# A change to a kernel

A Trainium2 kernel in raw Bass. Each change is traced through the code before it is run; then its result is given, and at the end why.

## The inputs

From the reference program:

~~~python
kernel_name = 'mk_seq_preln_d1_jaxref_r8_72e79f'
~~~

The reference program's inputs, by name, type and shape:

~~~text
L0_attn_x: float32 [2, 1024, 128]
L0_attn_W_attn: float32 [128, 384]
L0_attn_b_attn: float32 [384]
L0_attn_W_proj: float32 [128, 128]
L0_attn_b_proj: float32 [128]
L0_ffn_Wg: float32 [8, 128]
L0_ffn_W1: float32 [8, 512, 128]
L0_ffn_b1: float32 [8, 512]
L0_ffn_Wo: float32 [128, 256]
L0_ffn_bo: float32 [128]
~~~

## The kernel

This version passes the check below. Parts that the changes do not touch are left out, as marked.

~~~python
import concourse.bass as bass
from concourse import mybir
from contextlib import ExitStack
F32 = mybir.dt.float32
F32R = mybir.dt.float32r
U32 = mybir.dt.uint32
ALU = mybir.AluOpType
ACT = mybir.ActivationFunctionType
AX = mybir.AxisListType
P = 128
B, T, C = 2, 1024, 128
H, DH = 16, 8
WIN, POOLED, LEVELS = 64, 8, 4
NB = T // WIN
GH = 4
NG = H // GH
UNITS = B * NG
LK = LEVELS * POOLED
GK = GH * (LK - POOLED)
TT = T // P
SLOTS = 3
HR = GH * DH
VC = HR + GH
SR = SLOTS * HR
E, HID = 8, 256
TOPK = 2
LN_EPS, GATE_EPS = 1e-5, 1e-9
QSCALE = 1.0 / float(DH) ** 0.5
PAD = WIN
C_IDENT = 0
C_BAND = C_IDENT + P
C_POOLM = C_BAND + WIN
POOLC = sum(P // (POOLED << l) for l in range(LEVELS))
C_VMASK = C_POOLM + POOLC
C_DEN = C_VMASK + HR
C_IOTA = C_DEN + GH
C_HEAD = C_IOTA + E
C_BARRED = C_HEAD + GH
C_COLS = C_BARRED + WIN
def shape_constants(np):
    c = np.zeros((P, C_COLS), np.float32)
    c[:, C_IDENT:C_IDENT + P] = np.eye(P)
    key, qry = np.arange(P)[:, None], np.arange(WIN)[None, :]
    c[:, C_BAND:C_BAND + WIN] = np.where((key > qry) & (key <= qry + WIN), np.finfo(np.float32).max, 0.0)
    c[:, C_BARRED:C_BARRED + WIN] = np.where((key > qry) & (key <= qry + WIN), 0.0, -2.0 ** 127)
    weight = POOLED * 2.0 ** ((np.arange(P) % LK) // POOLED)
    at = C_POOLM
    for l in range(LEVELS):
        n = POOLED << l
        for i in range(P // n):
            c[i * n:(i + 1) * n, at] = 1.0 / n
            at += 1
    for j in range(GH):
        c[j * LK:(j + 1) * LK, C_VMASK + j * DH:C_VMASK + (j + 1) * DH] = weight[:LK, None]
        c[j * LK:(j + 1) * LK, C_DEN + j] = weight[:LK]
    c[:, C_IOTA:C_IOTA + E] = np.arange(E)
    for r in range(SR + 2 * GH):
        c[r, C_HEAD + r % GH] = 1.0
    return c
def weights_by_input(np, inputs):
    def paired(w, bias):
        rows = np.array(w, np.float32)
        rows[C - 1] = bias
        last = np.array(np.broadcast_to(w[C - 1], w.shape), np.float32)
        last[C - 1] = 0.0
        return rows, last
    def by_row(w):
        w = np.array(w, np.float32)
        for t in range(2):
            part = w[..., t * C:(t + 1) * C]
            part[...] = part.reshape(part.shape[:-1] + (NG, GH, DH)).swapaxes(-1, -3).reshape(part.shape).copy()
        return w
    wqkv, wqkv_last = paired(by_row(inputs["L0_attn_W_attn"]), by_row(inputs["L0_attn_b_attn"]))
    w1, w1_last = paired(np.asarray(inputs["L0_ffn_W1"]).transpose(2, 0, 1).reshape(C, E * 2 * HID), np.asarray(inputs["L0_ffn_b1"]).reshape(-1))
    wg, wg_last = paired(np.asarray(inputs["L0_ffn_Wg"]).T, 0.0)
    wo = np.asarray(inputs["L0_ffn_Wo"]).T.reshape(2, P, C).transpose(1, 0, 2)
    return {
        "x": inputs["L0_attn_x"], "wqkv": np.stack([wqkv, wqkv_last], 1), "w_proj": inputs["L0_attn_W_proj"], "b_proj": inputs["L0_attn_b_proj"],
        "wg": np.stack([wg, wg_last], 1), "w1": np.stack([w1.reshape(C, E, 2 * HID), w1_last.reshape(C, E, 2 * HID)], 2), "wo": wo,
        "b_o": inputs["L0_ffn_bo"], "shape_constants": shape_constants(np),
    }
GENERAL = {"xT", "pl", "qd", "kd", "k0", "qk", "kp", "v", "pv", "guard", "shiftT", "shiftR", "proj", "x2T", "gatelog", "hidT", "y"}
ACT_LAST = {"v", "hidT", "shiftR"}
ACT_FIRST = {"xT", "qk", "kp", "x2T", "qd", "kd", "k0"}
APART = {"k0"}
LAG = 3
GUARD_AT = [4, 3, 2, 2, 2, 2, 2]
DIRECT = [0, 1, 2, 4]
HEADS_BY_DVE = [("heads", u, j) for u in DIRECT for j in (2, 3)]
SPU = 2 + NB // 2
def schedule():
    s = [("stat", 0, 0), ("stat", 0, 1), ("apply", 0, 0), ("apply", 0, 1), ("xT", 0, 0), ("pl", 0), ("xT", 0, 1)]
    s += [("qd", 0), ("kd", 0), ("qd", 1), *[("heads", 0, j) for j in range(GH)], ("k0", 0), ("k0", 1)]
    s += [("guard", 0, 0), ("guard", 0, 1), ("shift", 0), ("keys lo", 0), ("keys lo", 1), ("qk", 0, 0, 0), ("qk", 0, 0, 1)]
    s += [("shiftR", 0), ("shiftR", 1), ("shift load", 0)]
    unmasked, local, norms = [], [], []
    def mask():
        s.append(("mask",) + unmasked.pop(0))
    def attend():
        u, k = local.pop(0)
        s.append(("out", u, k))
        if k % 4 == 1:
            s.extend(norms)
            norms.clear()
        if k % 4 == 3:
            norms.append(("values", u, k // 4))
        if k == NB // 2 - 1:
            norms.append(("norm", u))
    beside = {
        0: {0: [("v", 0, 0)], 1: [("v", 0, 1), ("kd", 1)], 2: [*[("heads", 1, j) for j in range(GH)], ("pv", 0, 0)], 3: [("pv", 0, 1)],
            4: [("qk", 0, 1, 0)], 5: [("qk", 0, 1, 1), ("pv", 0, 2)], 6: [("kp", 0)], 7: [("pv", 0, 3)]},
        1: {0: [("kd", 2)], 1: [("stat", 1, 0)], 2: [("heads", 2, j) for j in range(GH)], 4: [("stat", 1, 1)], 5: [("apply", 1, 0)],
            7: [("apply", 1, 1)], 8: [("xT", 1, 0)], 9: [("pl", 1)]},
        2: {0: [("xT", 1, 1)], 1: [("kp", 1)], 3: [("qk", 1, 0, 0)], 4: [("qk", 1, 0, 1)], 5: [("kd", 4)], 6: [("qk", 1, 1, 0)],
            7: [("heads", 4, j) for j in range(GH)], 8: [("qk", 1, 1, 1)]},
        3: {0: [("pv", 1, 0)], 1: [("pv", 1, 1)], 3: [("pv", 1, 2)], 5: [("pv", 1, 3)], 7: [("v", 1, 0)], 9: [("v", 1, 1)]},
        5: {0: [("rden", 0)], 6: [("spread", 0, 0)], 7: [("spread", 0, 1), ("proj", 0, 0)], 8: [("proj", 0, 1)], 9: [("stat2", 0, 0)]},
        6: {0: [("stat2", 0, 1)], 1: [("apply2", 0, 0)], 3: [("apply2", 0, 1)], 4: [("x2T", 0, 0)], 8: [("gate weights",), ("x2T", 0, 1)]},
        7: {0: [("gatelog", 0, 0)], 3: [("gatelog", 0, 1)], 4: [("gatelog", 0, 2)], 5: [("gatelog", 0, 3)],
            6: [("gate", 0, 0), ("gate", 0, 1)], 8: [("gate", 0, 2)]},
    }
    for i, (u, at) in enumerate([(4, 6), (4, 8), (5, 6), (5, 8), (6, 5), (6, 7), (7, 0), (7, 1)]):
        beside.setdefault(u, {}).setdefault(at, []).append(("w1", i))
    for u in range(UNITS):
        for i in range(SPU):
            s.append(("score", u, i))
            if unmasked:
                mask()
# ... lines 129 to 149 left out
    beside = {
        (0, 4): [("rden", 1)], (2, 4): [("spread", 1, 0), ("spread", 1, 1)], (3, 1): [("proj", 1, 0)],
        (3, 3): [("stat2", 1, 0)], (3, 5): [("proj", 1, 1)], (4, 2): [("stat2", 1, 1)], (4, 6): [("apply2", 1, 0)],
        (4, 7): [("apply2", 1, 1)], (5, 2): [("x2T", 1, 0)], (5, 4): [("x2T", 1, 1)], (6, 0): [("gatelog", 1, 0)],
        (6, 1): [("gatelog", 1, 1)], (6, 2): [("gatelog", 1, 2), ("gatelog", 1, 3), ("gate", 1, 0), ("gate", 1, 1)],
        (6, 5): [("gate", 1, 2)], (7, 7): [("gate", 1, 3)],
# ... lines 156 to 165 left out
SCHEDULE = schedule()
GEN = [s for s in SCHEDULE if s[0] in GENERAL]
GEN_AT = {s: n for n, s in enumerate(GEN)}
GEN_FIRST = [5, 6, 7, 0, 1, 2, 4, 5, 6, 7, 2, 1, 6, 7]
GEN_BANK = GEN_FIRST + [5 + n % 3 for n in range(len(GEN) - len(GEN_FIRST))]
GEN_PREV = [max([m for m in range(n) if GEN_BANK[m] == GEN_BANK[n]], default=None) for n in range(len(GEN))]
GEN_LAST = {b: max(n for n in range(len(GEN_FIRST)) if GEN_FIRST[n] == b) for b in (0, 1, 2, 4)}
SCORE_BANKS = 3
HID_BANKS = 5
P_RING = 5
SIG_RING, TMP_RING = 3, 5
LAST_BY_PE = 2
LAST_EXPERTS = [(B * TT - 1, e) for e in range(E - LAST_BY_PE, E)]
STAGES = 2
BARRED_BY_PE = (2, 5)
IDLE = {("xT", 0, 0): 22, ("guard", 0, 0): 4, ("score", 0, 0): 2}
IDLE_POOLING = 4
LN_TILES = TT // 2
def build(nc, x_d, wqkv_d, wproj_d, bproj_d, wg_d, w1_d, wo_d, bo_d, const_d, out_d):
    ctx = ExitStack()
    with ctx:
        def sb(name, shape, dt=F32):
            return ctx.enter_context(nc.sbuf_tensor(name, shape, dt))
        def sem(name):
            return ctx.enter_context(nc.semaphore(name))
# ... lines 191 to 196 left out
        denom = sb("denom", [P, T])
        wqkv = sb("wqkv_sb", [P, 2, 3 * C])[:, :, :]
        wqkv_parts = sb("wqkv_parts", [P, 2, 3 * C], F32R)
        wqkv_hi, wqkv_lo = (wqkv_parts[:, n, :] for n in range(2))
        w3_hi = sb("w3_hi", [P, 2, SLOTS, HR], F32R)
        w3_lo = sb("w3_lo", [P, 2, SLOTS, HR], F32R)
        wk3 = sb("wk3", [P, NG - 1, SLOTS, HR])
        w3 = wqkv[:, 0, 0:2 * C].rearrange("p (t r g) -> p t r g", t=2, g=NG)[:, :, :, 0].unsqueeze(2).broadcast_to([P, 2, SLOTS, HR])
        dcomp = sb("dcomp", [P, P])
        stage = denom[WIN:WIN + VC, :]
        q_dram = [nc.dram_tensor(f"q_rows{b}", (SLOTS * P, T), F32).ap() for b in range(B)]
        k_dram = [nc.dram_tensor(f"k_rows{b}", (2 * P, T), F32).ap() for b in range(B)]
        r_dram = [nc.dram_tensor(f"r_rows{b}", (H, T), F32).ap() for b in range(B)]
        p_dram = [nc.dram_tensor(f"p_rows{b}", (SLOTS * P, NB * LK), F32).ap() for b in range(B)]
        wproj = sb("wproj", [P, C])
        bproj_b = sb("bproj_b", [P, C])
        bo_b = sb("bo_b", [P, C])
        xT_hi = sb("xT_hi", [P, PAD + T], F32R)
        xT_lo = sb("xT_lo", [P, PAD + T], F32R)
        xpool = sb("xpool", [P, NB + LEVELS, LEVELS, POOLED])
        arena = sb("arena", [P, 4, T], F32R)
        q_hi, q_lo, k_hi, k_lo = (arena[:, n, :] for n in range(4))
        kpool = sb("kpool", [P, 2, NB * LK], F32R)
        kpool_hi, kpool_lo = kpool[:, 0, :], kpool[:, 1, :]
# ... lines 221 to 228 left out
        pkm = [sb(f"pkm{i}", [P, NB, GH, LK], F32R) for i in range(2)]
# ... lines 230 to 248 left out
        x2T = [(xT_hi, xT_lo), (kst[0], kst[1])]
# ... lines 250 to 261 left out
        hidT = [r.rearrange("p (a q) -> p a q", a=2) for r in ring[SIG_RING + TMP_RING + 2:]]
# ... lines 263 to 270 left out
        bank = [ctx.enter_context(nc.psum_tensor(f"bank{i}", [P, 512], F32)) for i in range(8)]
        def gen_bank(step):
            return bank[GEN_BANK[GEN_AT[step]]]
        x_in = [sem(f"x_in{b}") for b in range(3)]
# ... lines 275 to 281 left out
        wqkv_whole, wqkv_high = sem("wqkv_whole"), sem("wqkv_high")
# ... lines 283 to 286 left out
        gen_full = sem("gen_full")
        gen_hi = sem("gen_hi")
        gen_dve = sem("gen_dve")
# ... lines 290 to 294 left out
        qst_in = [sem(f"qst_in{i}") for i in range(2)]
        kst_in = [sem(f"kst_in{i}") for i in range(2)]
        qmk_in = [sem(f"qmk_in{i}") for i in range(2)]
        pkm_ready = sem("pkm_ready")
        shift_in = [sem(f"shift_in{i}") for i in range(2)]
        shift_heads_in = [sem(f"shift_heads_in{i}") for i in range(2)]
        pkm_in = [sem(f"pkm_in{i}") for i in range(2)]
        q_spilled, k_spilled, p_spilled = ([sem(f"{n}_spilled{b}") for b in range(B)] for n in ("q", "k", "p"))
        value_in = sem("value_in")
        score_full, exp_done, out_done, norm_done, vaug_ready = (sem(n) for n in ("score_full", "exp_done", "out_done", "norm_done", "vaug_ready"))
        spread_done, r_spilled = sem("spread_done"), sem("r_spilled")
        w1_whole, w1_high, w1_ready = sem("w1_whole"), sem("w1_high"), sem("w1_ready")
        wg_ready = sem("wg_ready")
        gsub_ready, gexp_ready = sem("gsub_ready"), sem("gexp_ready")
# ... lines 309 to 311 left out
        def wait_gen_done(eng, step):
            before = GEN[:GEN_AT[step] + 1]
            if step[0] in APART:
                eng.wait_ge(k0_done, sum(s[0] in APART for s in before))
            elif step[0] in ACT_LAST:
                eng.wait_ge(gen_act, sum(s[0] in ACT_LAST for s in before))
            else:
                eng.wait_ge(gen_dve, sum(s[0] not in ACT_LAST and s[0] not in APART for s in before))
        def barred_by_pe(lo):
            return lo % (NB // 2) in BARRED_BY_PE
        def wait_prob(eng, lo):
            if barred_by_pe(lo):
                eng.wait_ge(exp_done, lo // (NB // 2) * SPU + 2 + lo % (NB // 2) + 1)
            else:
                eng.wait_ge(mask_done, sum(not barred_by_pe(k) for k in range(lo + 1)))
        def wait_gen_full(eng, step):
            eng.wait_ge(gen_full, GEN_AT[step] + 1)
        def wait_gen_hi(eng, step):
            eng.wait_ge(gen_hi, sum(s[0] in ACT_FIRST for s in GEN[:GEN_AT[step] + 1]))
        def wait_unit_loads(eng, u, *sems):
            for pair, counts in sems:
                eng.wait_ge(pair[u % 2], 16 * sum(counts[u % 2:u + 1:2]))
        def head_columns(eng, u, j):
            wait_gen_done(eng, ("kd", u))
            if u >= 2:
                eng.wait_ge(score_full, (u - 2) * SPU + 2)
            out = pkm[u % 2][0:SR, :, j, :]
            src = pks[:, :].bitcast(F32).rearrange("p (c k) -> p c k", k=LK)
            mine = const[0:SR, C_HEAD + j:C_HEAD + j + 1]
            if ("heads", u, j) in HEADS_BY_DVE:
                eng.tensor_scalar(out, src, mine, None, ALU.mult).then_inc(pkm_ready, 1)
            else:
                eng.activation(out, src, ACT.Copy, scale=mine).then_inc(pkm_ready, 1)
        QST, KST, QMK = (qst_in, [0, 3, 3, 3, 3, 1, 1, 1]), (kst_in, [0, 3, 3, 3, 2, 2, 2, 2]), (qmk_in, [GH] * UNITS)
        SHIFT, SHIFT_HEADS = (shift_in, [0] + [1] * (UNITS - 1)), (shift_heads_in, [1] * UNITS)
        PKM = (pkm_in, [0 if u in DIRECT else GH for u in range(UNITS)])
        block = ctx.enter_context(nc.Block())
        @block.sync
        def _(sp):
            xv = x_d.rearrange("b (t p) c -> b p t c", p=P)
            sp.dma_start(xres[:, 0:TT // 2, :], xv[0, :, 0:TT // 2, :]).then_inc(x_in[0], 16)
            sp.dma_start(xres[:, TT // 2:TT, :], xv[0, :, TT // 2:TT, :]).then_inc(x_in[1], 16)
# ... lines 354 to 360 left out
            def move(dst, src):
                return sp.dma_start(dst.bitcast(F32), src.bitcast(F32))
            def load_w1(n):
                if n >= STAGES:
                    sp.wait_ge(w1_ready, n - STAGES + 1)
                sp.dma_start(w1_stage[n % STAGES][:, :, :], w1_d[:, n]).then_inc(w1_in[n % STAGES], 16)
            def spill(dst, src, loaded):
                move(dst, src).then_inc(loaded, 16)
            def spill_queries(b):
                wait_gen_done(sp, ("qk", b, 0, 1))
                spill(q_dram[b][0:P, :], q_hi, q_spilled[b])
                spill(q_dram[b][P:SLOTS * P, :].rearrange("(n p) t -> p n t", n=2), arena[:, 0:2, :], q_spilled[b])
            def spill_keys(b):
                wait_gen_done(sp, ("qk", b, 1, 1))
                spill(k_dram[b].rearrange("(n p) t -> p n t", n=2), arena[:, 2:4, :], k_spilled[b])
            def spill_pooled(b):
                wait_gen_done(sp, ("kp", b))
                spill(p_dram[b][2 * P:SLOTS * P, :], kpool_hi, p_spilled[b])
                spill(p_dram[b][0:2 * P, :].rearrange("(n p) t -> p n t", n=2), kpool[:, :, :], p_spilled[b])
            def load_queries(u):
                b, g, s = u // NG, u % NG, u % 2
                if u >= 2:
                    sp.wait_ge(score_full, (u - 2) * SPU + 2)
                    if u < 7:
                        wait_unit_loads(sp, u - 2, QMK)
                if u <= NG:
                    wait_gen_done(sp, ("qk", b, 0, 1))
                    for n, src in enumerate((q_hi, q_hi, q_lo)):
                        move(qst[s][n * HR:(n + 1) * HR, :], src[g:P:NG, :]).then_inc(qst_in[s], 16)
                    return
                sp.wait_ge(q_spilled[b], 32)
                sp.dma_start(qst[s][0:SR, :].bitcast(F32), q_dram[b][g:SLOTS * P:NG, :]).then_inc(qst_in[s], 16)
            def load_pooled(u):
                b, g, s = u // NG, u % NG, u % 2
                sp.wait_ge(p_spilled[b], 32)
                sp.wait_ge(score_full, (u - 2) * SPU + 2)
                for j in range(GH):
                    sp.dma_start(pkm[s][j:SR:GH, :, j, :].bitcast(F32),
                                 p_dram[b][GH * j + g:SLOTS * P:GH * NG, :].rearrange("r (c k) -> r c k", k=LK)).then_inc(pkm_in[s], 16)
            def load_keys(u):
                b, g, s = u // NG, u % NG, u % 2
                if u >= 2:
                    sp.wait_ge(score_full, (u - 1) * SPU)
                if u < NG:
                    wait_gen_done(sp, ("qk", 0, 1, 1))
                    for n, src in enumerate((k_hi, k_lo, k_hi)):
                        move(kst[s][n * HR:(n + 1) * HR, PAD:], src[g:P:NG, :]).then_inc(kst_in[s], 16)
                    return
                sp.wait_ge(k_spilled[b], 16)
                sp.dma_start(kst[s][0:2 * HR, PAD:].bitcast(F32), k_dram[b][g:2 * P:NG, :]).then_inc(kst_in[s], 16)
                sp.dma_start(kst[s][2 * HR:SR, PAD:].bitcast(F32), k_dram[b][g:P:NG, :]).then_inc(kst_in[s], 16)
            def load_head_queries(u):
                b, g, s = u // NG, u % NG, u % 2
                if u == 0:
                    wait_gen_done(sp, ("qd", 1))
                    sp.wait_ge(queries_blank, 1)
                elif u <= NG:
                    wait_unit_loads(sp, u, QST)
                    if u == 1:
                        sp.wait_ge(blank_act, 3)
                for j in range(GH):
                    if u <= NG:
                        move(qmk[s][j:SR:GH, j, :], qst[s][j:SR:GH, :]).then_inc(qmk_in[s], 16)
                    else:
                        sp.dma_start(qmk[s][j:SR:GH, j, :].bitcast(F32), q_dram[b][GH * j + g:SLOTS * P:GH * NG, :]).then_inc(qmk_in[s], 16)
            def gather_outputs(u):
                g = u % NG
                rows = slice(g * HR, (g + 1) * HR)
                sp.wait_ge(norm_done, u + 1)
                if u == NG:
                    wait_gen_full(sp, ("proj", 0, 1))
                    sp.wait_ge(rden_in, 16)
                sp.dma_start(dcomp[rows, :], stage[HR:VC, :]).then_inc(den_in, 16)
                sp.dma_start(attT[rows, :], stage[0:HR, :]).then_inc(value_in, 16)
            def load_reciprocals(b):
                sp.wait_ge(rden_ready, b + 1)
                if b:
                    sp.wait_ge(spread_done, 2)
                else:
                    sp.wait_ge(out_done, 8 * NG)
                sp.dma_start(r_dram[b], dcomp[:, :]).then_inc(r_spilled, 16)
                sp.wait_ge(r_spilled, 16 * (b + 1))
                sp.dma_start(rden, r_dram[b].unsqueeze(1).broadcast_to([H, DH, T])).then_inc(rden_in, 16)
            load_head_queries(0)
            load_queries(1)
            load_head_queries(1)
            load_keys(1)
            load_queries(2)
            spill_pooled(0)
            for u in range(1, UNITS):
                if u + 1 < UNITS:
                    load_keys(u + 1)
                    load_head_queries(u + 1)
                if u == NG - 2:
                    gather_outputs(u - 1)
                    spill_pooled(1)
                    load_queries(u + 2)
                    spill_queries(1)
                    spill_keys(1)
                    continue
                if u == NG + 1:
                    load_reciprocals(0)
                if u + 2 < UNITS:
                    load_queries(u + 2)
                    if u + 2 not in DIRECT:
                        load_pooled(u + 2)
                if u == NG:
                    gather_outputs(u - 1)
                if NG - 1 <= u < UNITS - 1:
                    for n in range(2):
                        load_w1(2 * (u - NG + 1) + n)
                if u < UNITS - 1 and u != NG:
# ... lines 473 to 482 left out
        def _(gp):
            steps = [0]
            def then(ins):
                steps[0] += 1
                ins.then_inc(pool_step, 1)
                gp.wait_ge(pool_step, steps[0])
            then(gp.memset(nhalf[:, :], -0.5))
            def rstd_of(n):
                cols = slice(LN_TILES * (n % 2), LN_TILES * (n % 2 + 1))
                gp.wait_ge(veps_ready, n + 1)
                gp.tensor_tensor(rstd[:, cols], veps[:, cols], nhalf[:, cols], ALU.pow).then_inc(rstd_ready, 1)
                if n >= 2 * B:
                    gp.wait_ge(rstd_ready, n + 1)
                    then(gp.tensor_tensor(nmr[:, cols], mv[:, cols, 0], rstd[:, cols], ALU.mult))
                    gp.tensor_scalar(nmr[:, cols], nmr[:, cols], -1.0, None, ALU.mult).then_inc(nmr_ready, 1)
            def add_bproj(b):
                gp.wait_ge(xn_ready, 2 * (b + 1))
                gp.wait_ge(late_in, 80)
                gp.tensor_tensor(xres[:, b * TT:(b + 1) * TT, :], xres[:, b * TT:(b + 1) * TT, :],
                                 bproj_b[:, :].unsqueeze(1).broadcast_to([P, TT, C]), ALU.add).then_inc(xb_ready, 1)
            def values_of(hu):
                u, h = hu // 2, hu % 2
                b, g = u // NG, u % NG
                if hu >= 2:
                    gp.wait_ge(out_done, 4 * (hu - 1))
                half = NB // 2
                for j in range(GH):
                    c0 = (g * GH + j) * DH
                    ins = gp.tensor_copy(vaug[hu % 2][:, :, j, j * DH:(j + 1) * DH], vwin[:, h * half:(h + 1) * half, c0:c0 + DH])
                ins.then_inc(vaug_ready, 1)
            def blank_queries(i):
                gp.memset(qmk[i][:, :, :].bitcast(F32), 0.0).then_inc(queries_blank, 1)
            def low_wqkv():
                gp.wait_ge(wqkv_high, 2)
                gp.wait_ge(xn_ready, 2)
                gp.tensor_tensor(w3_lo[:, :, :, :], w3, w3_hi[:, :, :, :].bitcast(F32), ALU.subtract).then_inc(wqkv_ready, 1)
                gp.tensor_tensor(wqkv_lo[:, :], wqkv[:, 0, :], wqkv_hi[:, :].bitcast(F32), ALU.subtract).then_inc(wqkv_ready, 1)
            def constants():
                gp.wait_ge(const_in, 16)
                gp.tensor_copy(ident_r[:, :], ident)
                gp.tensor_copy(bar, const[:, C_BARRED:C_BARRED + WIN]).then_inc(bar_ready, 1)
                for b in range(B):
                    ins = gp.tensor_copy(vpool[b][:, :, :, HR:VC].rearrange("p c g d -> p (c g) d"),
                                         const[:, C_DEN:C_DEN + GH].unsqueeze(1).broadcast_to([P, NB * NG, GH]))
                then(ins)
                for i in range(2):
                    gp.tensor_copy(pkm[i][SR:SR + 2 * GH, :, :, :],
                                   const[SR:SR + 2 * GH, C_HEAD:C_HEAD + GH].unsqueeze(1).unsqueeze(3).broadcast_to([2 * GH, NB, GH, LK])).then_inc(heads_ready, 1)
                    gp.wait_ge(heads_ready, i + 1)
            def half_windows(b, n):
                wait_gen_done(gp, ("v", b, n))
                k = 4 if n == 0 else 3
                if n == 0 and b:
                    gp.wait_ge(vaug_ready, UNITS)
                    gp.wait_ge(xb_ready, 1)
                    gp.wait_ge(rstd_ready, 2 * B)
                elif b == 0 and n:
                    gp.wait_ge(vaug_ready, 1)
                then(gp.tensor_copy(vwin[WIN:P, 8 * n:8 * n + 7:2, :], vwin[0:WIN, 8 * n + 1:8 * n + 8:2, :]))
                then(gp.tensor_copy(vwin[0:WIN, 8 * n + 2:8 * n + 2 * k + 1:2, :], vwin[WIN:P, 8 * n + 1:8 * n + 2 * k:2, :]))
            def whole_wqkv():
                gp.wait_ge(wqkv_in, 16)
                gp.tensor_tensor(wqkv[:, 0, :], wqkv[:, 0, :], wqkv[:, 1, :], ALU.subtract).then_inc(wqkv_whole, 1)
# ... lines 546 to 559 left out
            def whole_w1(n):
                st = w1_stage[n % STAGES]
                gp.wait_ge(w1_in[n % STAGES], 16 * (n // STAGES + 1))
                gp.tensor_tensor(st[:, 0, :], st[:, 0, :], st[:, 1, :], ALU.subtract).then_inc(w1_whole, 1)
            adds = 0
            for step in SCHEDULE:
# ... lines 566 to 591 left out
        def _(act):
            act.dma_start(wqkv, wqkv_d).then_inc(wqkv_in, 16)
            act.wait_ge(zeros_ready, 1)
            def blank_values(i):
                act.activation(vaug[i][:, :, :, :].rearrange("p c j d -> p (c j d)"), zeros[:, 0:1].broadcast_to([P, NB // 2 * GH * VC]),
                               ACT.Copy).then_inc(blank_act, 1)
            for i in range(2):
                blank_values(i)
            act.wait_ge(wqkv_whole, 1)
            act.activation(wqkv_hi[:, :], wqkv[:, 0, :], ACT.Copy).then_inc(wqkv_high, 1)
            act.activation(w3_hi[:, :, :, :], w3, ACT.Copy).then_inc(wqkv_high, 1)
            act.activation(wk3[:, :, :, :], wqkv[:, 0, C:2 * C].rearrange("p (r g) -> p g r", g=NG)[:, 0:NG - 1, :].unsqueeze(2)
                           .broadcast_to([P, NG - 1, SLOTS, HR]), ACT.Copy).then_inc(wqkv_high, 1)
            act.activation(qmk[1][:, :, :], zeros[:, 0:1].unsqueeze(2).broadcast_to([P, GH, T]), ACT.Copy).then_inc(blank_act, 1)
            sc = lo = hn = 0
            for step in SCHEDULE:
                kind = step[0]
                if kind == "xT":
                    _, b, n = step
                    wait_gen_full(act, step)
                    act.activation(xT_hi[:, PAD + 512 * n:PAD + 512 * (n + 1)], gen_bank(step)[:, :], ACT.Copy).then_inc(gen_hi, 1)
                elif kind == "qk":
                    _, b, t, n = step
# ... lines 615 to 618 left out
                    act.activation(arena[:, 2 * t, 512 * n:512 * (n + 1)], gen_bank(step)[:, :], ACT.Copy,
                                   scale=(QSCALE, 1.0)[t]).then_inc(gen_hi, 1)
                elif kind == "qd":
                    n = step[1]
                    wait_gen_full(act, step)
                    act.activation(qst[0][0:SR, 512 * n:512 * (n + 1)], gen_bank(step)[0:SR, :], ACT.Copy, scale=QSCALE).then_inc(gen_hi, 1)
                elif kind == "k0":
                    n = step[1]
                    wait_gen_full(act, step)
                    act.activation(kst[0][0:SR, PAD + 512 * n:PAD + 512 * (n + 1)], gen_bank(step)[0:SR, :], ACT.Copy).then_inc(gen_hi, 1)
                elif kind == "kd":
                    u = step[1]
                    wait_gen_full(act, step)
                    if u:
                        act.wait_ge(pkm_ready, GH * DIRECT.index(u))
                    act.activation(pks[:, :], gen_bank(step)[0:SR, :], ACT.Copy).then_inc(gen_hi, 1)
                elif kind == "shiftR":
                    h = step[1]
                    wait_gen_full(act, step)
                    act.activation(qst[0][SR:SR + 2 * GH, 512 * h:512 * (h + 1)], gen_bank(step)[SR:SR + 2 * GH, :], ACT.Copy).then_inc(gen_act, 1)
                elif kind == "shift load":
                    u = step[1]
                    s = u % 2
                    if u == 0:
                        wait_gen_done(act, ("shiftR", 1))
                        act.wait_ge(queries_blank, 1)
                        act.dma_start(qmk[0][SR:SR + 2, :, :].bitcast(F32),
                                      qst[0][SR:SR + 2 * GH, :].bitcast(F32)).then_inc(shift_heads_in[0], 16)
                    else:
                        wait_gen_done(act, ("shiftT", u))
                        if u == 1:
                            act.wait_ge(blank_act, 3)
                        if u == 2:
                            wait_unit_loads(act, 0, SHIFT_HEADS)
                        act.dma_start(qst[s][SR:SR + 2 * GH, :].bitcast(F32), nshiftT[:, :].bitcast(F32)).then_inc(shift_in[s], 16)
                        act.dma_start(qmk[s][SR:SR + 2, :, :].bitcast(F32), nshiftT[:, :].bitcast(F32)).then_inc(shift_heads_in[s], 16)
                elif kind == "kp":
                    b = step[1]
                    wait_gen_full(act, step)
                    if b:
                        act.wait_ge(p_spilled[0], 32)
                    act.activation(kpool_hi, gen_bank(step)[:, :], ACT.Copy).then_inc(gen_hi, 1)
                elif kind == "v":
                    _, b, n = step
                    wait_gen_full(act, step)
                    if b:
                        act.wait_ge(vaug_ready, UNITS)
                    full = gen_bank(step)[:, :].rearrange("p (w c) -> p w c", w=4)
                    act.activation(vwin[:, 8 * n + 1:8 * n + 8:2, :], full, ACT.Copy).then_inc(gen_act, 1)
                elif kind == "w1":
                    n = step[1]
                    act.wait_ge(w1_whole, n + 1)
                    if n == 0:
                        act.wait_ge(p_spilled[1], 32)
                    elif n == 4:
                        act.wait_ge(pkm_ready, GH * len(DIRECT))
                    act.activation(w1T_hi[n], w1_stage[n % STAGES][:, 0, :], ACT.Copy).then_inc(w1_high, 1)
                elif kind == "x2T":
                    _, b, n = step
                    wait_gen_full(act, step)
                    act.activation(x2T[b][0][:, PAD + 512 * n:PAD + 512 * (n + 1)], gen_bank(step)[:, :], ACT.Copy).then_inc(gen_hi, 1)
                elif kind == "apply2":
                    _, b, n = step
# ... lines 682 to 689 left out
                elif kind == "score":
                    _, u, i = step
                    act.wait_ge(score_full, sc + 1)
                    if i < 2:
                        if u >= 2:
# ... lines 695 to 718 left out
                elif kind == "hidden":
                    act.wait_ge(hid_full, hn + 1)
                    if hn == 0:
                        act.wait_ge(out_done, 8 * UNITS)
                    if hn >= SIG_RING:
                        act.wait_ge(hid_done, hn - SIG_RING + 1)
# ... lines 725 to 734 left out
        def _(dve):
            steps = [0]
            def then(ins):
                steps[0] += 1
                ins.then_inc(dve_step, 1)
                dve.wait_ge(dve_step, steps[0])
# ... lines 741 to 755 left out
            def normalise(tiles):
                o = LN_TILES * (lns[1] % 2)
                lns[1] += 1
                dve.wait_ge(rstd_ready, lns[1])
                for i, t in enumerate(tiles):
                    ins = dve.tensor_scalar(xnorm[:, t, 0:C - 1], xres[:, t, 0:C - 1], mv[:, o + i, 0:1], rstd[:, o + i:o + i + 1], ALU.subtract, ALU.mult)
                return ins
            def tiles_of(b, n):
                return range(b * TT + 4 * n, b * TT + 4 * n + 4)
# ... lines 765 to 805 left out
            for step in SCHEDULE:
                kind = step[0]
                if kind in GENERAL and kind not in ACT_LAST and kind not in APART:
                    bk = gen_bank(step)
                    (wait_gen_hi if kind in ACT_FIRST else wait_gen_full)(dve, step)
                if kind == "stat":
                    _, b, n = step
                    dve.wait_ge(x_in[n if b == 0 else 2], 16)
                    statistics(tiles_of(b, n))
                elif kind == "apply":
                    normalise(tiles_of(*step[1:])).then_inc(xn_ready, 1)
                elif kind == "xT":
                    _, b, n = step
                    cols = slice(PAD + 512 * n, PAD + 512 * (n + 1))
                    dve.tensor_tensor(xT_lo[:, cols], bk[:, :], xT_hi[:, cols].bitcast(F32), ALU.subtract).then_inc(gen_dve, 1)
                elif kind == "pl":
                    sums = bk[:, 0:TT * POOLC].rearrange("p (t n) -> p t n", n=POOLC)
# ... lines 823 to 829 left out
                    dve.tensor_copy(xpool[:, 8:NB, 3, :].rearrange("p r (t two) -> p r t two", two=2),
                                    sums[:, 0:4, 28:30].unsqueeze(1).broadcast_to([P, 8, 4, 2])).then_inc(gen_dve, 1)
                elif kind == "qd":
                    n = step[1]
                    cols = slice(512 * n, 512 * (n + 1))
                    low = slice(2 * HR, SR)
                    dve.scalar_tensor_tensor(qst[0][low, cols], bk[low, :], QSCALE, qst[0][low, cols].bitcast(F32), ALU.mult, ALU.subtract)\
                       .then_inc(gen_dve, 1)
                elif kind == "kd":
                    low = slice(HR, 2 * HR)
                    dve.tensor_tensor(pks[low, :], bk[low, :], pks[low, :].bitcast(F32), ALU.subtract).then_inc(gen_dve, 1)
                elif kind == "keys lo":
                    n = step[1]
                    cols = slice(PAD + 512 * n, PAD + 512 * (n + 1))
                    low = slice(HR, 2 * HR)
                    wait_gen_hi(dve, ("k0", n))
                    dve.tensor_tensor(kst[0][low, cols], gen_bank(("k0", n))[low, :], kst[0][low, cols].bitcast(F32), ALU.subtract)\
                       .then_inc(k0_done, 1)
                elif kind == "qk":
                    _, b, t, n = step
                    cols = slice(512 * n, 512 * (n + 1))
                    dve.scalar_tensor_tensor(arena[:, 2 * t + 1, cols], bk[:, :], (QSCALE, 1.0)[t],
                                             arena[:, 2 * t, cols].bitcast(F32), ALU.mult, ALU.subtract).then_inc(gen_dve, 1)
                elif kind == "kp":
                    dve.tensor_tensor(kpool_lo, bk[:, :], kpool_hi.bitcast(F32), ALU.subtract).then_inc(gen_dve, 1)
                elif kind == "pv":
                    _, b, m = step
                    dve.tensor_tensor(vpool[b][:, 4 * m:4 * m + 4, :, 0:HR].rearrange("p c g (j d) -> p (c g) j d", j=GH),
                                      bk[:, 0:4 * HR].rearrange("p (n d) -> p n d", d=DH).unsqueeze(2).broadcast_to([P, 4 * NG, GH, DH]),
                                      const[:, C_VMASK:C_VMASK + HR].rearrange("p (j d) -> p j d", j=GH).unsqueeze(1)
                                      .broadcast_to([P, 4 * NG, GH, DH]), ALU.mult).then_inc(gen_dve, 1)
                elif kind == "guard":
                    _, u, m = step
                    if u and m == 0:
                        dve.wait_ge(shift_ready, u)
                        wait_gen_full(dve, ("shiftT", u - 1) if u > 1 else ("shiftR", 1))
                    dve.tensor_reduce(nshift[:, :, :].rearrange("p j i -> p i j")[:, 4 * m:4 * m + 4, :],
                                      bk[:, 0:4 * GK].rearrange("p (i j k) -> p i j k", i=4, j=GH), AX.X, ALU.max, negate=True).then_inc(gen_dve, 1)
                elif kind == "shift":
                    u = step[1]
                    wait_gen_done(dve, ("guard", u, 1))
                    then(dve.tensor_copy(nshift_parts[:, 0, :, :], nshift[:, :, :]))
                    dve.tensor_tensor(nshift_parts[:, 1, :, :], nshift[:, :, :], nshift_parts[:, 0, :, :].bitcast(F32), ALU.subtract)\
                       .then_inc(shift_ready, 1)
                elif kind == "shiftT":
                    u = step[1]
                    if u > 1:
                        wait_unit_loads(dve, u - 1, SHIFT, SHIFT_HEADS)
                    dve.tensor_copy(nshiftT[:, :], bk[0:2 * GH * TT, 0:P]).then_inc(gen_dve, 1)
                elif step in HEADS_BY_DVE:
                    head_columns(dve, *step[1:])
                elif kind == "mask":
                    _, u, k = step
                    if not barred_by_pe(lo):
                        dve.wait_ge(exp_done, u * SPU + 2 + k + 1)
                        tile = prob[lo % P_RING][:, :, :, :].rearrange("p c j q -> p (c j) q")
                        dve.tensor_tensor(tile, tile, band.unsqueeze(1).broadcast_to([P, 2 * GH, WIN]), ALU.min).then_inc(mask_done, 1)
                    lo += 1
                elif kind == "rden":
# ... lines 889 to 896 left out
                elif kind == "proj":
# ... lines 898 to 900 left out
                    dve.tensor_tensor(xres[:, tiles, :], xres[:, tiles, :], bk[:, :].rearrange("p (t c) -> p t c", t=4), ALU.add)\
                       .then_inc(gen_dve, 1)
                elif kind == "stat2":
                    _, b, n = step
# ... lines 905 to 952 left out
        def _(pe):
            def split3(out, lhs, rhs, start=True, stop=True):
                pe.matmul(out, lhs[0], rhs[0], start=start, stop=False)
                pe.matmul(out, lhs[0], rhs[1], start=False, stop=False)
                return pe.matmul(out, lhs[1], rhs[0], start=False, stop=stop)
# ... lines 958 to 960 left out
            for step in SCHEDULE:
# ... lines 962 to 986 left out
                elif kind == "qd" or kind == "k0":
                    n, t = step[1], int(kind == "k0")
                    pe.wait_ge(wqkv_ready, 1)
                    wait_gen_done(pe, ("xT", 0, n))
                    cols = slice(PAD + 512 * n, PAD + 512 * (n + 1))
                    ins = split3(bk[0:SR, :], tuple(w[:, t, :, :].rearrange("p n r -> p (n r)") for w in (w3_hi, w3_lo)), (xT_hi[:, cols], xT_lo[:, cols]))
                elif kind == "kd":
                    u = step[1]
                    pe.wait_ge(wqkv_high, 3)
                    wait_gen_done(pe, ("pl", u // NG))
                    ins = pe.matmul(bk[0:SR, :], wk3[:, u % NG, :, :].rearrange("p n r -> p (n r)"), xpool[:, 0:NB, :, :].rearrange("p c l k -> p (c l k)"), start=True, stop=True)
                elif kind == "qk":
                    _, b, t, n = step
                    pe.wait_ge(wqkv_ready, 2)
                    wait_gen_done(pe, ("xT", b, n))
                    cols = slice(PAD + 512 * n, PAD + 512 * (n + 1))
                    ins = split3(bk[:, :], (wq, wk)[t], (xT_hi[:, cols], xT_lo[:, cols]))
                elif kind == "kp":
                    wait_gen_done(pe, ("pl", step[1]))
                    ins = pe.matmul(bk[:, :], wqkv[:, 0, C:2 * C], xpool[:, 0:NB, :, :].rearrange("p c l k -> p (c l k)"), start=True, stop=True)
                elif kind == "v":
                    _, b, n = step
                    wait_gen_done(pe, ("xT", b, n))
                    for i in range(4):
                        t = 4 * n + i
                        rows = slice(PAD + t * P, PAD + (t + 1) * P)
                        out = bk[:, i * C:(i + 1) * C]
                        ins = split3(out, (xT_hi[:, rows], xT_lo[:, rows]), wv)
                elif kind == "pv":
                    _, b, m = step
                    wait_gen_done(pe, ("pl", b))
                    for i in range(4):
                        keys = xpool[:, 4 * m + i, :, :].rearrange("p l k -> p (l k)")
# ... lines 1020 to 1022 left out
                elif kind == "guard":
                    _, u, m = step
                    if u == 0:
                        wait_gen_done(pe, ("qd", 1))
                    else:
                        wait_unit_loads(pe, u, QST)
                    if u in DIRECT:
                        pe.wait_ge(pkm_ready, GH * (DIRECT.index(u) + 1))
                    else:
                        wait_unit_loads(pe, u, PKM)
                    for i in range(4):
                        t = 4 * m + i
                        ins = pe.matmul(bk[:, i * GK:(i + 1) * GK], qst[u % 2][0:SR, t * P:(t + 1) * P],
                                        pkm[u % 2][0:SR, 2 * t, :, POOLED:LK], start=True, stop=True)
                elif kind == "shiftR":
                    pe.wait_ge(shift_ready, 1)
# ... lines 1039 to 1056 left out
                elif kind == "gatelog":
                    _, b, n = step
                    wait_gen_done(pe, ("x2T", b, 1))
                    pe.wait_ge(wg_ready, 1)
                    for t in (2 * n, 2 * n + 1):
# ... lines 1062 to 1078 left out
                elif kind == "y":
                    t = step[1]
                    wait_gen_done(pe, ("hidT", t))
                    if t == 0:
                        pe.wait_ge(late_in, 80)
# ... lines 1084 to 1164 left out
def kernel(**inputs):
# ... lines 1166 to 1170 left out
    for name, a in weights_by_input(np, inputs).items():
        arrays[name] = np.ascontiguousarray(a)
        args.append(nc.dram_tensor(name, arrays[name].shape, mybir.dt.from_np(arrays[name].dtype), kind="ExternalInput").ap())
    args.append(nc.dram_tensor("out", (B, T, C), F32, kind="ExternalOutput").ap())
# ... lines 1175 to 1178 left out
~~~

## The check

Each version is built for the chip and then run in the instruction-level simulator with its race detector on. The run must end, and the outputs must be finite and agree with the reference within bounds. A version can fail by a data race, a semaphore race, a deadlock, NaN or inf, wrong values, a read of memory that it has not written, or a refusal by the build. The simulator fills memory that was never written with NaN and refuses most reads of bytes that still belong to an earlier tile.

## Change 1, to the kernel above

~~~diff
--- before.py
+++ after.py
@@ -79,14 +79,13 @@
         "wg": np.stack([wg, wg_last], 1), "w1": np.stack([w1.reshape(C, E, 2 * HID), w1_last.reshape(C, E, 2 * HID)], 2), "wo": wo,
         "b_o": inputs["L0_ffn_bo"], "shape_constants": shape_constants(np),
     }
-GENERAL = {"xT", "pl", "qd", "kd", "k0", "qk", "kp", "v", "pv", "guard", "shiftT", "shiftR", "proj", "x2T", "gatelog", "hidT", "y"}
+GENERAL = {"xT", "pl", "qd", "kd", "k0", "qk", "v", "pv", "guard", "shiftT", "shiftR", "proj", "x2T", "gatelog", "hidT", "y"}
 ACT_LAST = {"v", "hidT", "shiftR"}
-ACT_FIRST = {"xT", "qk", "kp", "x2T", "qd", "kd", "k0"}
+ACT_FIRST = {"xT", "qk", "x2T", "qd", "kd", "k0"}
 APART = {"k0"}
 LAG = 3
-GUARD_AT = [4, 3, 2, 2, 2, 2, 2]
-DIRECT = [0, 1, 2, 4]
-HEADS_BY_DVE = [("heads", u, j) for u in DIRECT for j in (2, 3)]
+GUARD_AT = [4, 3, 4, 3, 3, 3, 3]
+HEADS_BY_DVE = [("heads", u, j) for u in range(UNITS) for j in (2, 3)]
 SPU = 2 + NB // 2
 def schedule():
     s = [("stat", 0, 0), ("stat", 0, 1), ("apply", 0, 0), ("apply", 0, 1), ("xT", 0, 0), ("pl", 0), ("xT", 0, 1)]
@@ -108,18 +107,20 @@
             norms.append(("norm", u))
     beside = {
         0: {0: [("v", 0, 0)], 1: [("v", 0, 1), ("kd", 1)], 2: [*[("heads", 1, j) for j in range(GH)], ("pv", 0, 0)], 3: [("pv", 0, 1)],
-            4: [("qk", 0, 1, 0)], 5: [("qk", 0, 1, 1), ("pv", 0, 2)], 6: [("kp", 0)], 7: [("pv", 0, 3)]},
-        1: {0: [("kd", 2)], 1: [("stat", 1, 0)], 2: [("heads", 2, j) for j in range(GH)], 4: [("stat", 1, 1)], 5: [("apply", 1, 0)],
+            4: [("qk", 0, 1, 0)], 5: [("qk", 0, 1, 1), ("pv", 0, 2)], 7: [("pv", 0, 3)]},
+        1: {1: [("stat", 1, 0)], 4: [("stat", 1, 1)], 5: [("apply", 1, 0)],
             7: [("apply", 1, 1)], 8: [("xT", 1, 0)], 9: [("pl", 1)]},
-        2: {0: [("xT", 1, 1)], 1: [("kp", 1)], 3: [("qk", 1, 0, 0)], 4: [("qk", 1, 0, 1)], 5: [("kd", 4)], 6: [("qk", 1, 1, 0)],
-            7: [("heads", 4, j) for j in range(GH)], 8: [("qk", 1, 1, 1)]},
+        2: {0: [("xT", 1, 1)], 3: [("qk", 1, 0, 0)], 4: [("qk", 1, 0, 1)], 6: [("qk", 1, 1, 0)], 8: [("qk", 1, 1, 1)]},
         3: {0: [("pv", 1, 0)], 1: [("pv", 1, 1)], 3: [("pv", 1, 2)], 5: [("pv", 1, 3)], 7: [("v", 1, 0)], 9: [("v", 1, 1)]},
         5: {0: [("rden", 0)], 6: [("spread", 0, 0)], 7: [("spread", 0, 1), ("proj", 0, 0)], 8: [("proj", 0, 1)], 9: [("stat2", 0, 0)]},
         6: {0: [("stat2", 0, 1)], 1: [("apply2", 0, 0)], 3: [("apply2", 0, 1)], 4: [("x2T", 0, 0)], 8: [("gate weights",), ("x2T", 0, 1)]},
         7: {0: [("gatelog", 0, 0)], 3: [("gatelog", 0, 1)], 4: [("gatelog", 0, 2)], 5: [("gatelog", 0, 3)],
             6: [("gate", 0, 0), ("gate", 0, 1)], 8: [("gate", 0, 2)]},
     }
-    for i, (u, at) in enumerate([(4, 6), (4, 8), (5, 6), (5, 8), (6, 5), (6, 7), (7, 0), (7, 1)]):
+    for u in range(2, UNITS):
+        beside.setdefault(u - 1, {}).setdefault(0, []).append(("kd", u))
+        beside[u - 1].setdefault(2, []).extend(("heads", u, j) for j in range(GH))
+    for i, (u, at) in enumerate([(4, 6), (4, 8), (5, 7), (5, 9), (6, 5), (6, 7), (7, 0), (7, 1)]):
         beside.setdefault(u, {}).setdefault(at, []).append(("w1", i))
     for u in range(UNITS):
         for i in range(SPU):
@@ -200,14 +201,13 @@
         wqkv_hi, wqkv_lo = (wqkv_parts[:, n, :] for n in range(2))
         w3_hi = sb("w3_hi", [P, 2, SLOTS, HR], F32R)
         w3_lo = sb("w3_lo", [P, 2, SLOTS, HR], F32R)
-        wk3 = sb("wk3", [P, NG - 1, SLOTS, HR])
+        wk3 = sb("wk3", [P, NG, SLOTS, HR])
         w3 = wqkv[:, 0, 0:2 * C].rearrange("p (t r g) -> p t r g", t=2, g=NG)[:, :, :, 0].unsqueeze(2).broadcast_to([P, 2, SLOTS, HR])
         dcomp = sb("dcomp", [P, P])
         stage = denom[WIN:WIN + VC, :]
         q_dram = [nc.dram_tensor(f"q_rows{b}", (SLOTS * P, T), F32).ap() for b in range(B)]
         k_dram = [nc.dram_tensor(f"k_rows{b}", (2 * P, T), F32).ap() for b in range(B)]
         r_dram = [nc.dram_tensor(f"r_rows{b}", (H, T), F32).ap() for b in range(B)]
-        p_dram = [nc.dram_tensor(f"p_rows{b}", (SLOTS * P, NB * LK), F32).ap() for b in range(B)]
         wproj = sb("wproj", [P, C])
         bproj_b = sb("bproj_b", [P, C])
         bo_b = sb("bo_b", [P, C])
@@ -298,8 +298,7 @@
         pkm_ready = sem("pkm_ready")
         shift_in = [sem(f"shift_in{i}") for i in range(2)]
         shift_heads_in = [sem(f"shift_heads_in{i}") for i in range(2)]
-        pkm_in = [sem(f"pkm_in{i}") for i in range(2)]
-        q_spilled, k_spilled, p_spilled = ([sem(f"{n}_spilled{b}") for b in range(B)] for n in ("q", "k", "p"))
+        q_spilled, k_spilled = ([sem(f"{n}_spilled{b}") for b in range(B)] for n in ("q", "k"))
         value_in = sem("value_in")
         score_full, exp_done, out_done, norm_done, vaug_ready = (sem(n) for n in ("score_full", "exp_done", "out_done", "norm_done", "vaug_ready"))
         spread_done, r_spilled = sem("spread_done"), sem("r_spilled")
@@ -344,7 +343,6 @@
                 eng.activation(out, src, ACT.Copy, scale=mine).then_inc(pkm_ready, 1)
         QST, KST, QMK = (qst_in, [0, 3, 3, 3, 3, 1, 1, 1]), (kst_in, [0, 3, 3, 3, 2, 2, 2, 2]), (qmk_in, [GH] * UNITS)
         SHIFT, SHIFT_HEADS = (shift_in, [0] + [1] * (UNITS - 1)), (shift_heads_in, [1] * UNITS)
-        PKM = (pkm_in, [0 if u in DIRECT else GH for u in range(UNITS)])
         block = ctx.enter_context(nc.Block())
         @block.sync
         def _(sp):
@@ -373,10 +371,6 @@
             def spill_keys(b):
                 wait_gen_done(sp, ("qk", b, 1, 1))
                 spill(k_dram[b].rearrange("(n p) t -> p n t", n=2), arena[:, 2:4, :], k_spilled[b])
-            def spill_pooled(b):
-                wait_gen_done(sp, ("kp", b))
-                spill(p_dram[b][2 * P:SLOTS * P, :], kpool_hi, p_spilled[b])
-                spill(p_dram[b][0:2 * P, :].rearrange("(n p) t -> p n t", n=2), kpool[:, :, :], p_spilled[b])
             def load_queries(u):
                 b, g, s = u // NG, u % NG, u % 2
                 if u >= 2:
@@ -390,13 +384,6 @@
                     return
                 sp.wait_ge(q_spilled[b], 32)
                 sp.dma_start(qst[s][0:SR, :].bitcast(F32), q_dram[b][g:SLOTS * P:NG, :]).then_inc(qst_in[s], 16)
-            def load_pooled(u):
-                b, g, s = u // NG, u % NG, u % 2
-                sp.wait_ge(p_spilled[b], 32)
-                sp.wait_ge(score_full, (u - 2) * SPU + 2)
-                for j in range(GH):
-                    sp.dma_start(pkm[s][j:SR:GH, :, j, :].bitcast(F32),
-                                 p_dram[b][GH * j + g:SLOTS * P:GH * NG, :].rearrange("r (c k) -> r c k", k=LK)).then_inc(pkm_in[s], 16)
             def load_keys(u):
                 b, g, s = u // NG, u % NG, u % 2
                 if u >= 2:
@@ -446,14 +433,12 @@
             load_head_queries(1)
             load_keys(1)
             load_queries(2)
-            spill_pooled(0)
             for u in range(1, UNITS):
                 if u + 1 < UNITS:
                     load_keys(u + 1)
                     load_head_queries(u + 1)
                 if u == NG - 2:
                     gather_outputs(u - 1)
-                    spill_pooled(1)
                     load_queries(u + 2)
                     spill_queries(1)
                     spill_keys(1)
@@ -462,8 +447,6 @@
                     load_reciprocals(0)
                 if u + 2 < UNITS:
                     load_queries(u + 2)
-                    if u + 2 not in DIRECT:
-                        load_pooled(u + 2)
                 if u == NG:
                     gather_outputs(u - 1)
                 if NG - 1 <= u < UNITS - 1:
@@ -600,8 +583,8 @@
             act.wait_ge(wqkv_whole, 1)
             act.activation(wqkv_hi[:, :], wqkv[:, 0, :], ACT.Copy).then_inc(wqkv_high, 1)
             act.activation(w3_hi[:, :, :, :], w3, ACT.Copy).then_inc(wqkv_high, 1)
-            act.activation(wk3[:, :, :, :], wqkv[:, 0, C:2 * C].rearrange("p (r g) -> p g r", g=NG)[:, 0:NG - 1, :].unsqueeze(2)
-                           .broadcast_to([P, NG - 1, SLOTS, HR]), ACT.Copy).then_inc(wqkv_high, 1)
+            act.activation(wk3[:, :, :, :], wqkv[:, 0, C:2 * C].rearrange("p (r g) -> p g r", g=NG).unsqueeze(2)
+                           .broadcast_to([P, NG, SLOTS, HR]), ACT.Copy).then_inc(wqkv_high, 1)
             act.activation(qmk[1][:, :, :], zeros[:, 0:1].unsqueeze(2).broadcast_to([P, GH, T]), ACT.Copy).then_inc(blank_act, 1)
             sc = lo = hn = 0
             for step in SCHEDULE:
@@ -630,7 +613,7 @@
                     u = step[1]
                     wait_gen_full(act, step)
                     if u:
-                        act.wait_ge(pkm_ready, GH * DIRECT.index(u))
+                        act.wait_ge(pkm_ready, GH * u)
                     act.activation(pks[:, :], gen_bank(step)[0:SR, :], ACT.Copy).then_inc(gen_hi, 1)
                 elif kind == "shiftR":
                     h = step[1]
@@ -652,12 +635,6 @@
                             wait_unit_loads(act, 0, SHIFT_HEADS)
                         act.dma_start(qst[s][SR:SR + 2 * GH, :].bitcast(F32), nshiftT[:, :].bitcast(F32)).then_inc(shift_in[s], 16)
                         act.dma_start(qmk[s][SR:SR + 2, :, :].bitcast(F32), nshiftT[:, :].bitcast(F32)).then_inc(shift_heads_in[s], 16)
-                elif kind == "kp":
-                    b = step[1]
-                    wait_gen_full(act, step)
-                    if b:
-                        act.wait_ge(p_spilled[0], 32)
-                    act.activation(kpool_hi, gen_bank(step)[:, :], ACT.Copy).then_inc(gen_hi, 1)
                 elif kind == "v":
                     _, b, n = step
                     wait_gen_full(act, step)
@@ -668,10 +645,8 @@
                 elif kind == "w1":
                     n = step[1]
                     act.wait_ge(w1_whole, n + 1)
-                    if n == 0:
-                        act.wait_ge(p_spilled[1], 32)
-                    elif n == 4:
-                        act.wait_ge(pkm_ready, GH * len(DIRECT))
+                    if n == 4:
+                        act.wait_ge(pkm_ready, GH * UNITS)
                     act.activation(w1T_hi[n], w1_stage[n % STAGES][:, 0, :], ACT.Copy).then_inc(w1_high, 1)
                 elif kind == "x2T":
                     _, b, n = step
@@ -850,8 +825,6 @@
                     cols = slice(512 * n, 512 * (n + 1))
                     dve.scalar_tensor_tensor(arena[:, 2 * t + 1, cols], bk[:, :], (QSCALE, 1.0)[t],
                                              arena[:, 2 * t, cols].bitcast(F32), ALU.mult, ALU.subtract).then_inc(gen_dve, 1)
-                elif kind == "kp":
-                    dve.tensor_tensor(kpool_lo, bk[:, :], kpool_hi.bitcast(F32), ALU.subtract).then_inc(gen_dve, 1)
                 elif kind == "pv":
                     _, b, m = step
                     dve.tensor_tensor(vpool[b][:, 4 * m:4 * m + 4, :, 0:HR].rearrange("p c g (j d) -> p (c g) j d", j=GH),
@@ -1001,9 +974,6 @@
                     wait_gen_done(pe, ("xT", b, n))
                     cols = slice(PAD + 512 * n, PAD + 512 * (n + 1))
                     ins = split3(bk[:, :], (wq, wk)[t], (xT_hi[:, cols], xT_lo[:, cols]))
-                elif kind == "kp":
-                    wait_gen_done(pe, ("pl", step[1]))
-                    ins = pe.matmul(bk[:, :], wqkv[:, 0, C:2 * C], xpool[:, 0:NB, :, :].rearrange("p c l k -> p (c l k)"), start=True, stop=True)
                 elif kind == "v":
                     _, b, n = step
                     wait_gen_done(pe, ("xT", b, n))
@@ -1026,10 +996,7 @@
                         wait_gen_done(pe, ("qd", 1))
                     else:
                         wait_unit_loads(pe, u, QST)
-                    if u in DIRECT:
-                        pe.wait_ge(pkm_ready, GH * (DIRECT.index(u) + 1))
-                    else:
-                        wait_unit_loads(pe, u, PKM)
+                    pe.wait_ge(pkm_ready, GH * (u + 1))
                     for i in range(4):
                         t = 4 * m + i
                         ins = pe.matmul(bk[:, i * GK:(i + 1) * GK], qst[u % 2][0:SR, t * P:(t + 1) * P],
~~~

### Trace

1. The diff, hunk by hunk.
- `GENERAL`, `ACT_FIRST`: "kp" leaves both. `GUARD_AT` changes, `DIRECT` goes, and `HEADS_BY_DVE` covers all 8 units for j 2 and 3.
- `beside`: `kp` entries go; `kd(2)`, `kd(4)` and their heads leave the literal. A loop puts `kd(u)` at unit u-1 slot 0 and the heads at slot 2 for u = 2..7. Two w1 slots move.
- `wk3`: NG-1 = 3 groups become 4. `p_dram`, `pkm_in`, `p_spilled`, `PKM`, `spill_pooled` and `load_pooled` go.
- ACT: the wk3 copy covers all groups; `kd` waits `GH * u`; `kp` goes; the w1 waits change.
- DVE and PE: the `kp` branches go; guard waits `pkm_ready >= GH * (u + 1)`.

2. Counts of `pkm_ready`. Heads(u) give 4 increments: j 0 and 1 on ACT, 2 and 3 on DVE. `kd(1)` waits 4, `kd(2)` waits 8, `kd(7)` waits 28. Guard(0) needs 4, guard(3) needs 16, guard(7) needs 32. Could increments of unit u+1 stand in for those of unit u? ACT reaches heads(u+1) only after its own `kd(u+1)`, which waits `GH*(u+1)`. DVE reaches them after `wait_gen_hi` for that kd, which follows the same ACT wait. The counts are closed.

3. Deadlock over the pkm slots. Heads(3) write `pkm[1]` after `score_full >= (3-2)*10+2 = 12`. They sit in unit 2 at slot 2, after score(2,2), so scores 11 and 12 were issued long before. Heads(2) need 2 and heads(7) need 52, met in unit 6. The head positions precede guards at slots 3 or 4, taking `GUARD_AT[u]` as the slot for guard(u+1); the emitting lines are left out. No cycle is visible.

4. The pks buffer. ACT overwrites it at `kd(u)` after `GH*u` head increments, which covers all reads for the previous unit. DVE then subtracts into rows 32..63, and `head_columns` waits `wait_gen_done(eng, ("kd", u))`. Closed.

5. wk3. The source `(r g) -> p g r` with g = 4 gives [P,4,32], then unsqueeze and broadcast to [P,4,3,32], matching the tile. Growth is 96*4 = 384 bytes per partition. The old `u % NG` for u = 3 would index past the tile; now it is legal. PE waits `wqkv_high >= 3`, which the wk3 copy increments last. Closed.

6. Removed waits. `p_spilled[1]` before w1 0 guarded a reader of kpool, and both kpool's `kp` writers and that spill are gone. The w1 4 wait becomes 32; heads(7) sit at unit 6 slot 2 and w1 4 at unit 6 slot 5, so the issue order allows it. What `w1T_hi` aliases is left out, so early w1 writes against `kd(6)` and `kd(7)` reads cannot be settled.

7. What does each `kd` read? PE issues `pe.matmul(bk[0:SR, :], wk3[:, u % NG, ...], xpool[:, 0:NB, ...])` after `wait_gen_done(pe, ("pl", u // NG))`. xpool is one tensor, `[P, NB + LEVELS, LEVELS, POOLED]`, with no batch index. DVE's `pl` writes it, e.g. `dve.tensor_copy(xpool[:, 8:NB, 3, :]...)`, again with no batch index. So `pl(1)` replaces batch 0's pooled columns.

8. Positions against `pl(1)`, which stays at unit 1 slot 9. `kd(1)` is at unit 0 slot 1; `kd(2)` is now at unit 1 slot 0; all `pv(0, m)` are in unit 0. These precede it on PE, and DVE's `wait_gen_full` for `pl(1)` covers them. For u = 3 the loop does `beside.setdefault(2, {}).setdefault(0, [])`, giving unit 2 slot 0 = [xT(1,1), kd(3)]. That follows `pl(1)`. Before the change unit 3 took its rows from `p_dram[0]`, filled from `kp(0)` in unit 0, so no batch 0 reader came after `pl(1)`. Unit 4's `kd` at unit 3 slot 0 reads batch 1 and waits for `pl(1)`, which is right.

9. Is `kd(3)` ordered with DVE's `pl(1)` write? Its own wait is on `("pl", 0)`, a `gen_dve` count reached in the first steps. The other candidate is the bank wait through `GEN_PREV`. Past the first 14 steps, banks are `5 + n % 3`. With pl(1) = n, xT(1,1) = n+1, kd(3) = n+2, the previous user of kd(3)'s bank is n-1, xT(1,0). That is the general step just before `pl(1)`, so its `gen_dve` count is one less than pl(1)'s. It does not cover the xpool writes.

10. Does another chain close it? The `out` steps near there wait `mask_done` for windows behind the score by LAG = 3, whose masks precede pl(1) in DVE order. Score(2,0) takes its shift from a guard at unit 1 slot 3; the exact slot of shiftT(2) is left out, but it would have to fall after slot 9's `pl` to help. In the other direction, DVE waits only `gen_full` for `pl(1)`, one matmul group earlier than `kd(3)`. Separate engines run unsynchronized apart from semaphores, as the Trainium skill's architecture page states, so the PE read and the DVE writes of xpool are unordered on the printed waits.

11. Consequence for values: if the read comes late, unit 3 gets batch 1's pooled keys for its shift of batch 0. The maximum guard would be taken with wrong keys, and pooled scores using the same pkm would be wrong. No order yields a sound program: a read that completes before the write is only luck.

12. Weighing. Counts, wk3 and the pkm reuse close. The fault is `kd(3)` after `pl(1)` over the single xpool. The missing order between DVE's write and PE's read comes first, as a race. Wrong values are the alternative if a left-out wait happens to put pl(1) first. The forecast is a data race on xpool.

Verdict before the run: it fails with a data race (chance of passing: 4 in 100).

### Result

The version failed with a data race.

~~~text
RaceCondition: Single-core race (core 0)
WRITE(xpool) without proper synchronization with prior op READ(xpool) which is PE instruction #420, but this WRITE is only synchronized with PE instructions through #407.
Prior Instruction I-3320 :  PE Matmult wait:S[gen_dve]>=2 out=[dt.float32@bank6_set:[[512, 96], [1, 512]]] in=[dt.float32@xpool_set:[[640, 128], [1, 512]], dt.float32@wk3_set+288:[[384, 128], [1, 96]]] start_tensor_calc=True stop_tensor_calc=True tile_size=(128, 128) tile_position=(0, 0)  update:S[gen_full]++1
Current Instruction I-1860 : DVE TensorCopy wait:S[gen_full]>=32 out=[dt.float32@xpool_set+32:[[640, 128], [32, 16], [1, 8]]] in=[dt.float32@bank7_set:[[512, 128], [30, 8], [1, 16]]] 
~~~

## Trying a fix

Steps 8 to 10 found it: PE #420 is `kd(3)`, since `wk3_set+288` is 3 × 96; the DVE write is `pl(1)`, whose `gen_full>=32` stops before it. Placing `kd(3)` ahead of `pl(1)` keeps batch 0's columns.

~~~diff
--- before.py
+++ after.py
@@ -110,5 +110,5 @@
             4: [("qk", 0, 1, 0)], 5: [("qk", 0, 1, 1), ("pv", 0, 2)], 7: [("pv", 0, 3)]},
         1: {1: [("stat", 1, 0)], 4: [("stat", 1, 1)], 5: [("apply", 1, 0)],
-            7: [("apply", 1, 1)], 8: [("xT", 1, 0)], 9: [("pl", 1)]},
+            7: [("apply", 1, 1)], 8: [("xT", 1, 0)], 9: [("kd", NG - 1), ("pl", 1)]},
         2: {0: [("xT", 1, 1)], 3: [("qk", 1, 0, 0)], 4: [("qk", 1, 0, 1)], 6: [("qk", 1, 1, 0)], 8: [("qk", 1, 1, 1)]},
         3: {0: [("pv", 1, 0)], 1: [("pv", 1, 1)], 3: [("pv", 1, 2)], 5: [("pv", 1, 3)], 7: [("v", 1, 0)], 9: [("v", 1, 1)]},
@@ -119,5 +119,6 @@
     }
     for u in range(2, UNITS):
-        beside.setdefault(u - 1, {}).setdefault(0, []).append(("kd", u))
+        if u != NG - 1:
+            beside.setdefault(u - 1, {}).setdefault(0, []).append(("kd", u))
         beside[u - 1].setdefault(2, []).extend(("heads", u, j) for j in range(GH))
     for i, (u, at) in enumerate([(4, 6), (4, 8), (5, 7), (5, 9), (6, 5), (6, 7), (7, 0), (7, 1)]):
~~~

The in-order `gen_full` wait for `pl(1)` now includes `kd(3)`, so the read ends before `xpool` changes. ACT still waits for 12 `pkm_ready` increments before replacing `pks`; those heads stand at unit 1 slot 2, earlier. Heads(3) remain in unit 2, and no memory is added. Bank numbers follow the new order by rule. The remaining risk is a second fault around the moved `w1` steps or their left-out aliases. Chance of passing: 82 in 100.

The patched version passed the check.

The run confirms that the race is gone and that the `w1` moves raise no fault in the simulator; the patched version was not run on a chip. The patch cures the fault and gives up only the uniform slot of `kd(3)`. "those heads stand at unit 1 slot 2" is false: of the 12 increments only heads(2)'s four do; the rest come earlier. `wk3_set+288` alone would fit `kd(7)` too; the message's `gen_dve>=2`, the count for `pl(0)`, leaves only `kd(3)`. The order of steps within a slot is set in left-out lines; the pass bears out that `kd(3)` goes first.

## Why change 1 failed

The rule comes from the code and the message. A write that refills a shared buffer read by another engine has to be ordered after the last read of the old contents, by its own wait or through a chain of waits. `xpool` has one copy for both batches. Before the change, `kp(0)` and `p_dram[0]` supplied unit 3, so no batch 0 read came after the refill. A chip could give wrong results: the architecture page says engines synchronise only through semaphores, and `kd(3)` may read batch 1's columns or a mixture (not run).

The trace in hindsight. The forecast was right. Steps 8 and 9 decided it: `kd(3)` after `pl(1)`, and a bank wait that reaches only xT(1,0). The message names the read-then-write direction, which step 10 touched.

Step 10 is false in "one matmul group earlier than `kd(3)`": xT(1,1) lies between, so it is two, 32 against 34. Step 3 is false in "met in unit 6": the 52nd score is score(5,1), in unit 5. Step 11's "No order yields a sound program" is too wide: a wait that puts the read first does, as the patch shows.

Steps 3 and 10 rest on left-out lines for guard, mask and shiftT places. The result shows that those waits do not order the write after the read of `kd(3)`. Step 6's doubt over `w1T_hi` ends for the simulator, since the patched version passes. Step 11's wrong values also go with the patch.

To carry over. When a change recomputes per unit what a stored copy used to supply, list each new read of the shared source buffer and place it against the step that refills that buffer for the next batch, then check that the writer's wait, directly or through a chain of waits, covers the last read of the old contents.
